# A change to a kernel

A Trainium2 kernel in raw Bass. Each change is traced through the code before it is run; then its result is given, and at the end why.

## The inputs

From the reference program:

~~~python
kernel_name = 'mk_prb_d2_jaxref_r4_0341c4'
~~~

The reference program's inputs, by name, type and shape:

~~~text
L0_attn_hidden_states: float32 [1, 4096, 256]
L0_attn_c_attn_w: float32 [256, 768]
L0_attn_c_attn_b: float32 [768]
L0_attn_c_proj_w: float32 [256, 256]
L0_attn_c_proj_b: float32 [256]
L0_ffn_kernel: bfloat16 [256, 256]
L0_ffn_input_scale: float32 [1]
L0_ffn_kernel_scale: float32 [1]
L0_ffn_bias: bfloat16 [256]
L1_attn_Wqkv: float32 [256, 768]
L1_attn_Wproj: float32 [256, 256]
L1_ffn_n1_w: float32 [256]
L1_ffn_n2_w: float32 [256]
L1_ffn_wq: float32 [256, 256]
L1_ffn_wk: float32 [256, 256]
L1_ffn_wv: float32 [256, 256]
L1_ffn_wo: float32 [256, 256]
L1_ffn_qn_w: float32 [16]
L1_ffn_kn_w: float32 [16]
L1_ffn_gate_w: float32 [4, 256]
L1_ffn_e0_up: float32 [512, 256]
L1_ffn_e0_down: float32 [256, 512]
L1_ffn_e1_w1: float32 [512, 256]
L1_ffn_e1_w2: float32 [512, 256]
L1_ffn_e1_down: float32 [256, 512]
L1_ffn_e2_l1: float32 [512, 256]
L1_ffn_e2_l2: float32 [512, 512]
L1_ffn_e2_l3: float32 [512, 512]
L1_ffn_e2_l4: float32 [256, 512]
L1_ffn_e3_down: float32 [256, 256]
L1_ffn_e3_up: float32 [512, 256]
L1_ffn_e3_out: float32 [256, 512]
~~~

## The kernel

This version passes the check below. Parts that the changes do not touch are left out, as marked.

~~~python
from contextlib import ExitStack
import numpy as np
import concourse.bass as bass
from concourse import mybir
F32 = mybir.dt.float32
BF16 = mybir.dt.bfloat16
F16 = mybir.dt.float16
U32 = mybir.dt.uint32
F32R = mybir.dt.float32r
ALU = mybir.AluOpType
ACT = mybir.ActivationFunctionType
AX = mybir.AxisListType
P = 128
TOKENS, DIM = 4096, 256
HEADS, HEAD_DIM = 16, 16
STRIP = 512
STRIPS = TOKENS // STRIP
BLOCKS = STRIP // P
DC = DIM // P
GROUP = 4
GROUPS = HEADS // GROUP
GCOL = 32
# ... lines 23 to 33 left out
LN_EPS = 1e-5
# ... lines 35 to 37 left out
QK = 2 * DIM
# ... lines 39 to 44 left out
        self.engine, self.sem, self.n = engine, sem, 0
    def then(self, instruction):
        instruction.then_inc(self.sem, 1)
        self.n += 1
    def settle(self):
        self.engine.wait_ge(self.sem, self.n)
def rows_of(dram, strip):
    return dram[strip * STRIP:(strip + 1) * STRIP, :].rearrange("(b p) n -> p b n", p=P)
# ... lines 53 to 55 left out
def products(pe, out_ap, left, right, chunks):
    pairs = [(l, r, c) for c in range(chunks) for l, r in ((0, 0), (0, 1), (1, 0))]
    for n, (l, r, c) in enumerate(pairs):
        m = pe.matmul(out_ap, left(l, c), right(r, c), start=(n == 0), stop=(n == len(pairs) - 1))
    return m
def _build(nc, ctx, d, out):
    pe, dve, act, pool, sp = nc.tensor, nc.vector, nc.scalar, nc.gpsimd, nc.sync
    def sem(name):
        return ctx.enter_context(nc.semaphore(name))
    def sbuf(stack, name, shape, dt=F32):
        return stack.enter_context(nc.sbuf_tensor(name, shape, dt))
    def scratch(name, shape, dt=F32):
        return nc.dram_tensor(name, shape, dt).ap()
    base_d = scratch("base_scratch", (TOKENS, DIM))
    x1_d = scratch("x1_scratch", (TOKENS, DIM))
    xn_d = scratch("xn_scratch", (TOKENS, DIM))
    parts_d = [[scratch(f"parts_scratch{a}_{s}", (QK, TOKENS)) for s in range(2)] for a in range(3)]
# ... lines 73 to 76 left out
    psum = ctx.enter_context(nc.psum_tensor("psum", [P, 8, 512], F32))
    ident = sbuf(ctx, "ident", [P, P])
    tri_query = sbuf(ctx, "tri_query", [P, P], BF16)
    consts_in = sem("consts_in")
    chain, pool_chain = Chain(dve, sem("dve_chain")), Chain(pool, sem("pool_chain"))
    w = {}
    def matrix(stack, name, src, n_in, n_out, first=0):
        shape = [P, n_in // P, n_out - first]
        high, low = sbuf(stack, name + "_high", shape, F32R), sbuf(stack, name + "_low", shape, F32R)
        w[name] = (high, low)
        view = src[:, first:n_out].rearrange("(c p) n -> p c n", p=P)
        return [(view[:, c, :], high[:, c, :], low[:, c, :]) for c in range(n_in // P)]
    def stage_end(finals):
        for engine in (pe, dve, act, pool, sp):
            for last_sem, value in finals:
                engine.wait_ge(last_sem, value)
    def newton(ve, rs, t):
        chain.then(dve.tensor_tensor(t, rs, rs, ALU.mult))
        chain.settle()
        chain.then(dve.tensor_tensor(t, t, ve, ALU.mult))
        chain.settle()
        chain.then(dve.tensor_scalar(t, t, -0.5, 1.5, ALU.mult, ALU.add))
        chain.settle()
        return dve.tensor_tensor(rs, rs, t, ALU.mult)
# ... lines 101 to 103 left out
    mask_k2 = sbuf(sparse_early, "mask_k2", [P, 2, 2 * P * STRIDE - STRIP], F16)
    eye2_h = sbuf(sparse_early, "eye2_h", [P, 2, P], F16)
    tri0_q2 = sbuf(sparse_early, "tri0_q2", [P, 2, P], F16)
    tri0_k2 = sbuf(sparse_early, "tri0_k2", [P, 2, P], F16)
    sparse_halves = ((eye2_h, "c_ident_h"), (mask_k2, "c_mask_k"), (tri0_q2, "c_tri0_q"), (tri0_k2, "c_tri0_k"))
    sparse_masks_in = sem("masks_sparse_in")
    SPARSE_MASKS = 16 * (1 + 2 * len(sparse_halves))
    def load_halves(tile, name, loaded):
        for odd in range(2):
# ... lines 113 to 126 stand in the diff
        qk_done, qk_copied, v_done, v_biased = sem("qk0_done"), sem("qk0_copied"), sem("v0_done"), sem("v0_biased")
        parts_turned, part_high_set, part_low_set = sem("parts0_turned"), sem("part0_high_set"), sem("part0_low_set")
        ones_filled, ones_stored = sem("ones_filled"), sem("ones_stored")
        strided_set, strided_stored = sem("strided_set"), sem("strided_stored")
        gemm8_done, y_copied, summed = sem("gemm8_done"), sem("y_copied"), sem("base_summed")
        stage = [sbuf(st1, f"stage1_{i}", [P, 3 * DIM]) for i in range(DC)]
        bqkv = sbuf(st1, "bqkv0", [P, 3 * DIM])
        bqk_t = sbuf(st1, "bqk_t", [P, QK // P])
        bproj = sbuf(st1, "bproj0", [P, DIM])
# ... lines 136 to 142 stand in the diff
        q8_b = sbuf(st1, "q8_b", [P, DC, STRIP])
        q8_c = sbuf(st1, "q8_c", [P, DC, STRIP])
        q8_x = sbuf(st1, "q8_x", [P, DC, STRIP], BF16)
        xns = [sbuf(st1, f"xn_s{i}", [P, BLOCKS, DIM]) for i in range(2)]
        xt = [(sbuf(st1, f"xt_high{i}", [P, DC, STRIP], F32R), sbuf(st1, f"xt_low{i}", [P, DC, STRIP], F32R)) for i in range(2)]
        xqs = [sbuf(st1, f"xq_s{i}", [P, DC, STRIP], BF16) for i in range(2)]
        qkns = [sbuf(st1, f"qkn_s{i}", [P, BLOCKS, QK]) for i in range(2)]
        ves = [sbuf(st1, f"ve_s{i}", [P, BLOCKS, HEADS * GCOL]) for i in range(2)]
# ... lines 151 to 168 stand in the diff
                              (kraw[:], d["L0_ffn_kernel"].rearrange("(c p) n -> p c n", p=P)),
                              (bias8[:], d["L0_ffn_bias"].partition_broadcast(P)),
                              (scales[:, 0:1], d["L0_ffn_input_scale"].partition_broadcast(P)),
                              (scales[:, 1:2], d["L0_ffn_kernel_scale"].partition_broadcast(P))):
                sp.dma_start(tile, src).then_inc(weights_in, 16)
# ... lines 174 to 213 stand in the diff
            for s in range(STRIPS):
                high_low = xt[s % 2]
                pe.wait_ge(xt_split, s + 1)
                for b in range(BLOCKS):
                    tok = slice(b * P, (b + 1) * P)
                    i = BLOCKS * s + b
                    if i >= 2:
                        pe.wait_ge(qk_copied, i - 1)
                    products(pe, psum[:, 4 + i % 2, :], lambda l, c: high_low[l][:, c, tok],
                             lambda r, c: wqkv[r][:, c, 0:QK], DC).then_inc(qk_done, 1)
                    half = b // 2
                    if b % 2 == 0 and s >= 1:
                        pe.wait_ge(y_copied, 2 * (s - 1) + half + 1)
                    m = products(pe, psum[:, 6 + half, b % 2 * DIM:(b % 2 + 1) * DIM], lambda l, c: high_low[l][:, c, tok],
# ... lines 228 to 247 stand in the diff
                    for b in (2 * half, 2 * half + 1):
                        for c in range(DC):
# ... lines 250 to 255 stand in the diff
                act.activation(small[:, 1, :], small[:, 0, :], ACT.Sqrt).then_inc(rooted, 1)
            def high(s):
                act.wait_ge(turned, s + 1)
# ... lines 259 to 265 stand in the diff
                    act.wait_ge(quantised, n)
                act.activation(q8_c[:, :, 0:width], q8_a[:, :, 0:width], ACT.Square).then_inc(squared, 1)
            def square_nans(n, width):
                act.wait_ge(marked, n + 1)
# ... lines 270 to 320 stand in the diff
                chain.then(newton(ve, rs, t))
                chain.settle()
                if s >= 2:
                    dve.wait_ge(turned, s - 1)
                for b in range(BLOCKS):
                    m = dve.tensor_scalar(xn[:, b, :], x[:, b, :], mv[:, b, 0:1], rs[:, b:b + 1], ALU.subtract, ALU.mult)
                    if b < BLOCKS - 1:
                        chain.then(m)
# ... lines 329 to 339 stand in the diff
                chain.settle()
                chain.then(dve.tensor_tensor(a, a, b, ALU.add))
                chain.settle()
                dve.tensor_tensor(a, a, b, ALU.subtract).then_inc(rounded, 1)
            def find_nans(n, width):
                c = q8_c[:, :, 0:width]
                dve.wait_ge(squared, n + 1)
                dve.tensor_scalar(c, c, FP8_FIRST_NAN ** 2, 3e38, ALU.is_ge, ALU.mult).then_inc(marked, 1)
            def write(n, width, out_tile):
                dve.wait_ge(rounded, n + 1)
# ... lines 350 to 362 stand in the diff
                dve.wait_ge(stage_in[c], 16)
                chain.then(dve.tensor_copy(wqkv[0][:, c, :], stage[c][:]))
                chain.settle()
                dve.tensor_tensor(wqkv[1][:, c, :], stage[c][:], wqkv[0][:, c, :].bitcast(F32), ALU.subtract).then_inc(wqkv_split, 1)
            dve.wait_ge(weights_in, 7 * 16)
# ... lines 368 to 380 stand in the diff
                        dve.wait_ge(v_stored[s % 2], 64 * (s // 2))
                    for i in range(2):
                        b = 2 * half + i
                        dve.tensor_tensor(
# ... lines 385 to 451 stand in the diff
        sparse = jobs == (0,)
        held = 4 if sparse else 8
        loads = 16 * (13 if sparse else 6)
        per_unit = loads + 32
        earlier = 0 if sparse else 4 * (16 * 13 + 32)
        groups = [(a, g) for a in jobs for g in range(GROUPS)]
        units = [(a, g, j if n % 2 == 0 else STRIPS - 1 - j) for n, (a, g) in enumerate(groups) for j in range(STRIPS)]
        sizes = [NSTR // P + 1 if sparse else BLOCKS * (j + 1) for _, _, j in units]
# ... lines 460 to 475 left out
        at = 0
        def emit_tiles(goal):
            nonlocal at
            while at < min(goal, len(ahead)):
                n, tile = ahead[at]
                first_tile = at == 0 or ahead[at - 1][0] != n
# ... lines 482 to 484 left out
                of_unit = at - 4 * (ends[n] - sizes[n])
                if of_unit == 5 and n >= 1:
                    order.append(("hand", n - 1, None))
                at += 1
                if at == 4 * ends[n]:
# ... lines 490 to 513 left out
        with ExitStack() as st:
# ... lines 515 to 556 left out
            def load_keys(queue, group, tokens, loaded):
                a, g = groups[group]
                for odd in range(2):
                    for i, (_, part) in enumerate(TERMS):
                        src = parts_d[a][part][DIM + g * GROUP * HEAD_DIM:DIM + (g + 1) * GROUP * HEAD_DIM, tokens]
                        first_row = odd * HALF + i * HEAD_DIM
                        queue.dma_start(keys[group % 2][first_row:first_row + HEAD_DIM, :, tokens].bitcast(F32),
                                        src.rearrange("(h o e) t -> o e h t", o=2, e=HEAD_DIM)[odd]).then_inc(loaded, 16)
# ... lines 565 to 567 left out
            def load_strided(g):
                for odd in range(2):
                    for i, (_, part) in enumerate(TERMS):
                        src = str_d[part][g * GROUP * HEAD_DIM:(g + 1) * GROUP * HEAD_DIM, :]
                        first_row = odd * HALF + i * HEAD_DIM
                        sp.dma_start(str_keys[g][first_row:first_row + HEAD_DIM, :, :].bitcast(F32),
                                     src.rearrange("(h o e) t -> o e h t", o=2, e=HEAD_DIM)[odd]).then_inc(str_in[g], 16)
                sp.dma_start(str_values[g][:], v_d[0][g].rearrange("(c p e) n -> p c e n", p=P, e=STRIDE)
                             [:, :, STRIDE - 1, :]).then_inc(str_in[g], 16)
            def attend_sp():
                def load_queries(n):
# ... lines 579 to 581 left out
                    for odd in range(2):
                        for i, (part, _) in enumerate(TERMS):
                            src = parts_d[a][part][g * GROUP * HEAD_DIM:(g + 1) * GROUP * HEAD_DIM, j * STRIP:(j + 1) * STRIP]
                            first_row = odd * HALF + i * HEAD_DIM
                            sp.dma_start(queries[n % held][first_row:first_row + HEAD_DIM, :, :].bitcast(F32),
                                         src.rearrange("(h o e) t -> o e h t", o=2, e=HEAD_DIM)[odd]).then_inc(queries_in[n % 8], 16)
                    if sparse:
                        for odd in range(2):
                            for i, (_, part) in enumerate(TERMS):
                                src = parts_d[a][part][DIM + g * GROUP * HEAD_DIM:DIM + (g + 1) * GROUP * HEAD_DIM, j * STRIP:(j + 1) * STRIP]
                                first_row = odd * HALF + i * HEAD_DIM
                                sp.dma_start(keys[n % held][first_row:first_row + HEAD_DIM, :, :].bitcast(F32),
                                             src.rearrange("(h o e) t -> o e h t", o=2, e=HEAD_DIM)[odd]).then_inc(queries_in[n % 8], 16)
                        sp.dma_start(values[n % held][:], v_d[a][g, j * STRIP:(j + 1) * STRIP, :].rearrange("(b p) n -> p b n", p=P)).then_inc(queries_in[n % 8], 16)
                def load_split(i):
                    tiles, loaded, chunks = splits
                    src, high, _ = chunks[i]
                    if i >= 2:
                        sp.wait_ge(split_done, i - 1)
                    sp.dma_start(tiles[i % 2][:, 0:high.shape[1]], src).then_inc(loaded[i % 2], 16)
# ... lines 602 to 615 left out
                for kind, n, what in order:
# ... lines 617 to 626 left out
                    elif kind == "out":
# ... lines 628 to 630 left out
                        sp.dma_start(rows_of(ao_d[a], j)[:, :, cols], aos[n % 2][:]).then_inc(ao_stored[n % 2], 16)
# ... lines 632 to 639 left out
            def attend_pe():
                def rows(h, n):
                    return slice(h % 2 * HALF, h % 2 * HALF + n)
                def add_masks(banks, mask, start, stop):
                    for part in range(2):
                        for odd, bank in banks:
                            own = slice(odd * HALF, (odd + 1) * HALF)
                            addend = mask[own, part, :]
                            if bank.shape[1] > addend.shape[1]:
                                addend = addend.unsqueeze(1).broadcast_to([HALF, BLOCKS, P])
                            m = pe.matmul(bank, eye2[own, part, :], addend, start=start and part == 0, stop=stop and part == 1)
# ... lines 651 to 655 left out
                for kind, n, what in order:
# ... lines 657 to 661 left out
                    if kind in ("tile", "hand", "out"):
                        e = side_at[kind, n, what]
                        bank = psum[:, 5 + e % 3, :]
                        if e >= 3:
                            pe.wait_ge(side_freed, e - 2)
                    if kind == "tile":
# ... lines 668 to 684 left out
                        else:
                            width = (b + 1) * P if kc == j else STRIP
                            m = pe.matmul(bank[:, 0:width], q[rows(h, TROWS), h // 2, b * P:(b + 1) * P],
                                          k[rows(h, TROWS), h // 2, kc * STRIP:kc * STRIP + width], start=True, stop=True)
                        m.then_inc(side_filled, 1)
                    elif kind == "hand":
                        pe.wait_ge(negated, past + n + 1)
                        pe.transpose(bank[0:MROWS * GROUP * BLOCKS, 0:P], neg_parts[n % 2][:].bitcast(F32).rearrange("p o s h b -> p (o s h b)"),
                                     ident[:]).then_inc(side_filled, 1)
                    elif kind == "out":
                        pe.wait_ge(pv_copied, past + n + 1)
                        for b in range(BLOCKS):
                            m = pe.transpose(bank[:, b * P:(b + 1) * P], outs[n % 2][:, b * P:(b + 1) * P], ident[:])
# ... lines 698 to 702 left out
                    elif kind == "score":
# ... lines 704 to 710 left out
                        pair = [psum[:, at2, :], psum[:, at2 + 1, :]]
# ... lines 712 to 729 left out
                        else:
                            add_masks(list(enumerate(pair)), tri0_k2, True, False)
                            for b in range(BLOCKS):
                                at = b * P
# ... lines 734 to 760 left out
            def attend_act():
                if sparse:
                    act.wait_ge(bias_set, 1)
                for n, (a, g, j) in enumerate(units):
                    for c in range(sizes[n]):
# ... lines 766 to 769 left out
                        for half in range(2):
# ... lines 771 to 775 left out
                            act.activation(probs[i % 6][:, :, first_col:STRIP], psum[:, at2:at2 + 2, first_col:STRIP],
                                           ACT.Exp, scale=SCALE, **extra).then_inc(exp_done, 1)
# ... lines 778 to 780 left out
                    act.activation(outs[n % 2][:], psum[:, 4, :], ACT.Copy).then_inc(pv_copied, 1)
            def attend_dve():
# ... lines 783 to 793 left out
                for kind, n, what in order:
                    if kind == "tile":
# ... lines 796 to 800 left out
                        if kc in ("strided", j):
                            width, mask = STRIP, None
# ... lines 803 to 805 left out
                            else:
                                width = (b + 1) * P
# ... lines 808 to 819 left out
                    elif kind == "negate":
# ... lines 821 to 825 left out
                        high = n3[:, :, 0].rearrange("p o h b -> p h o b")
                        low = n3[:, :, 1].rearrange("p o h b -> p h o b")
# ... lines 828 to 832 left out
                        dve.tensor_tensor(low, negs, high.bitcast(F32), ALU.subtract).then_inc(negated, 1)
                    elif kind == "hand":
# ... lines 835 to 838 left out
                        dve.tensor_copy(neg_rows[n % 2][:], psum[0:MROWS * GROUP * BLOCKS, 5 + e % 3, 0:P]).then_inc(side_freed, 1)
                    elif kind == "out":
# ... lines 841 to 843 left out
                        turned = bank.rearrange("p (b h n) -> p b h n", b=BLOCKS, n=GCOL)
# ... lines 845 to 848 left out
                        dve.tensor_tensor(aos[n % 2][:].rearrange("p b (h n) -> p b h n", h=GROUP), turned[:, :, :, 0:HEAD_DIM],
                                          r[:].unsqueeze(3).broadcast_to([P, BLOCKS, GROUP, HEAD_DIM]), ALU.mult).then_inc(side_freed, 1)
            def attend_pool():
                tiles, loaded, chunks = splits
                def load(group):
                    if group == 1:
                        pool.wait_ge(weighed, ends[0])
                    else:
                        pool.wait_ge(weighed, ends[STRIPS * (group - 1) - 1])
                    load_keys(pool, group, slice(0, TOKENS), keys_in[group % 2])
                    load_values(pool, group)
# ... lines 860 to 863 left out
                for i, (src, high, low) in enumerate(chunks):
                    part = tiles[i % 2][:, 0:high.shape[1]]
# ... lines 866 to 868 left out
                    pool.tensor_tensor(low, part, high.bitcast(F32), ALU.subtract).then_inc(split_done, 1)
# ... lines 870 to 883 left out
        chunk for name, src, n_out in (("wproj0", d["L0_attn_c_proj_w"], DIM), ("w_rotary", d["L1_attn_Wqkv"], 3 * DIM),
                                       ("w_moe_qkv", d["moe_qkv"], 3 * DIM))
        for chunk in matrix(middle_early, name, src, DIM, n_out)]), 0)
    with sparse_early, middle_early, ExitStack() as st3:
        weights_in = sem("middle_weights_in")
        base_in, ao_in = ([sem(f"{k}{i}") for i in range(2)] for k in ("base_in", "ao0_in"))
        x1_stored, xn_stored = ([sem(f"{k}{i}") for i in range(2)] for k in ("x1_stored", "xn1_stored"))
        v_stored = [sem(f"v{i}_stored") for i in (1, 2)]
        parts_stored = [sem(f"parts1_{i}_stored") for i in range(2)]
        ones_set = sem("v1_ones_set")
        ao_turned, ao_high_set, ao_split = sem("ao_turned"), sem("ao_high_set"), sem("ao_split")
        x1_done, x1_summed, var_ready, rooted, normed = (
# ... lines 896 to 898 left out
        head_copied, head_squared, head_summed, scaled, heads_ready = (
            sem("head_copied"), sem("head_squared"), sem("head_summed"), sem("heads_scaled"), sem("heads_ready"))
        v_done, v_copied = sem("v1_done"), sem("v1_copied")
        parts_turned, part_high_set, part_low_set = sem("parts1_turned"), sem("part1_high_set"), sem("part1_low_set")
# ... lines 903 to 906 left out
        xs = [sbuf(st3, f"base_in{i}", [P, BLOCKS, DIM]) for i in range(2)]
        aos = [sbuf(st3, f"ao_in{i}", [P, BLOCKS, DIM]) for i in range(2)]
        aot = (sbuf(st3, "aot_high", [P, DC, STRIP], F32R), sbuf(st3, "aot_low", [P, DC, STRIP], F32R))
        xns = [sbuf(st3, f"xn1_s{i}", [P, BLOCKS, DIM]) for i in range(2)]
        hs = sbuf(st3, "h_s", [P, BLOCKS, DIM])
        xts = [(sbuf(st3, f"xt1_high{i}", [P, DC, STRIP], F32R), sbuf(st3, f"xt1_low{i}", [P, DC, STRIP], F32R)) for i in range(2)]
        qkns = [sbuf(st3, f"qkn1_s{i}", [P, BLOCKS, QK]) for i in range(3)]
        ves = [sbuf(st3, f"ve1_s{i}", [P, BLOCKS, HEADS * GCOL]) for i in range(2)]
        st_, mv = sbuf(st3, "ln1_stats", [P, BLOCKS, 6]), sbuf(st3, "ln1_mv", [P, BLOCKS, 2])
# ... lines 916 to 923 left out
        parts = [tuple(sbuf(st3, f"part1_{i}_{k}", [P, QK // P, STRIP], F32R) for k in ("high", "low")) for i in range(2)]
# ... lines 925 to 939 left out
        def pair(kind, n, half):
            at = 2 * (pair_at[kind, n, half] % 2)
            return psum[:, at:at + 2, :]
# ... lines 943 to 950 left out
        def middle_sp():
            def load(s):
                if s >= 2:
                    sp.wait_ge(x1_stored[s % 2], 16 * (s // 2))
                    sp.wait_ge(normed, s - 1)
                sp.dma_start(xs[s % 2][:], rows_of(base_d, s)).then_inc(base_in[s % 2], 16)
                if s >= 2:
                    sp.wait_ge(ao_turned, s - 1)
                sp.dma_start(aos[s % 2][:], rows_of(ao_d[0], s)).then_inc(ao_in[s % 2], 16)
            def store_x(s):
                sp.wait_ge(x1_summed, 2 * (s + 1))
                sp.dma_start(rows_of(x1_d, s), xs[s % 2][:]).then_inc(x1_stored[s % 2], 16)
                sp.wait_ge(normed, s + 1)
                sp.dma_start(rows_of(xn_d, s), xns[s % 2][:]).then_inc(xn_stored[s % 2], 16)
            def store_v(s, a):
                sp.wait_ge(v_copied, 8 * s + 4 * a)
                for g in range(GROUPS):
                    dst = v_d[a][g, s * STRIP:(s + 1) * STRIP, :].rearrange("(b p) n -> p b n", p=P)
                    sp.dma_start(dst, ves[a - 1][:, :, g * GROUP * GCOL:(g + 1) * GROUP * GCOL]).then_inc(v_stored[a - 1], 16)
            def store_parts(s, a):
                k = parts_at[s, a]
                sp.wait_ge(part_low_set, 2 * (k + 1))
                for i in range(2):
                    dst = parts_d[a][i][:, s * STRIP:(s + 1) * STRIP].rearrange("(m p) t -> p m t", p=P)
                    sp.dma_start(dst, parts[k % 2][i][:].bitcast(F32)).then_inc(parts_stored[k % 2], 16)
            load(0)
            for tile, src in ((n1[:], d["L1_ffn_n1_w"].partition_broadcast(P)),
# ... lines 978 to 980 left out
                sp.dma_start(tile, src).then_inc(weights_in, 16)
# ... lines 982 to 994 left out
        def middle_pe():
            def wait_pair(kind, n, half):
                at = pair_at[kind, n, half]
                if at >= 2:
# ... lines 999 to 1003 left out
                    else:
                        pe.wait_ge(part_low_set, 2 * k + which + 1)
# ... lines 1006 to 1010 left out
            def turn_attention(s):
                wait_pair("ao", s, 0)
                pe.wait_ge(ao_in[s % 2], 16 * (s // 2 + 1))
                turn(aos[s % 2], pair("ao", s, 0)).then_inc(ao_turned, 1)
# ... lines 1015 to 1023 left out
            def turn_x(s):
                wait_pair("x", s, 0)
                pe.wait_ge(normed, s + 1)
                turn(xns[s % 2], pair("x", s, 0)).then_inc(x_turned, 1)
                wait_pair("x", s, 1)
                pe.wait_ge(h_ready, s + 1)
                turn(hs, pair("x", s, 1)).then_inc(x_turned, 1)
# ... lines 1031 to 1092 left out
            def root(kind, s):
                at = root_at[kind, s]
                act.wait_ge(var_ready, at + 1)
                which = hsmall if kind == "heads" else small
                act.activation(which[:, 1, :], which[:, 0, :], ACT.Sqrt).then_inc(rooted, 1)
# ... lines 1098 to 1245 left out
                    dve.tensor_tensor(low_part[:, fs, :], pair("parts", k, half), high[:, fs, :].bitcast(F32), ALU.subtract).then_inc(part_low_set, 1)
# ... lines 1247 to 1319 left out
    for tile, src in ((wo[:], d["L1_ffn_wo"].rearrange("(c p) n -> p c n", p=P)[:, :, MASKED:DIM]),
                      (wp[:], d["L1_attn_Wproj"].rearrange("(c p) n -> p c n", p=P)),
                      (n2[:], d["L1_ffn_n2_w"].partition_broadcast(P)), (lower[:], d["c_lower"])):
# ... lines 1323 to 1333 left out
        var_ready, rooted, xf_ready, summed = sem("var2_ready"), sem("rooted2"), sem("xf_ready"), sem("end_summed")
# ... lines 1335 to 1352 left out
        turn_bank = psum[:, 0:2, :]
# ... lines 1354 to 1717 left out
    part = np.arange(P)[:, None]
# ... lines 1719 to 1764 left out
~~~

## The check

Each version is built for the chip and then run in the instruction-level simulator with its race detector on. The run must end, and the outputs must be finite and agree with the reference within bounds. A version can fail by a data race, a semaphore race, a deadlock, NaN or inf, wrong values, a read of memory that it has not written, or a refusal by the build. The simulator fills memory that was never written with NaN and refuses most reads of bytes that still belong to an earlier tile.

## Change 1, to the kernel above

~~~diff
--- before.py
+++ after.py
@@ -113,14 +113,15 @@
             sp.dma_start(tile[odd * HALF:(odd + 1) * HALF, :, :],
                          d[name][:, 0:tile.shape[2]].rearrange("(a r) n -> r a n", r=HALF)).then_inc(loaded, 16)
     with ExitStack() as st1:
-        weights_in, base_stored = sem("embed_weights_in"), [sem(f"base_stored{i}") for i in range(3)]
+        weights_in, base_stored = sem("embed_weights_in"), [sem(f"base_stored{i}") for i in range(4)]
         stage_in = [sem(f"wqkv_in{i}") for i in range(DC)]
-        x_in = [sem(f"x_in{i}") for i in range(3)]
+        x_in = [sem(f"x_in{i}") for i in range(4)]
         v_stored = [sem(f"v0_stored{i}") for i in range(2)]
-        parts_stored = sem("parts0_stored")
+        parts_stored = [sem(f"parts0_{i}_stored") for i in range(2)]
         ones_set, based = sem("v0_ones_set"), sem("based")
         var_ready, rooted, normed = sem("var0_ready"), sem("rooted0"), sem("normed0")
         turned, xt_high_set, xt_split = sem("xn_turned"), sem("xt_high_set"), sem("xt_split")
+        xt_rounded, scaled = sem("fp8_xt_rounded"), sem("fp8_scaled")
         wqkv_split = sem("wqkv_split")
         rounded, squared, marked, nan_squared, quantised = (
             sem("fp8_rounded"), sem("fp8_squared"), sem("fp8_marked"), sem("fp8_nan_squared"), sem("fp8_quantised"))
@@ -136,7 +137,7 @@
         kraw = sbuf(st1, "fp8_w_raw", [P, DC, DIM], BF16)
         bias8 = sbuf(st1, "fp8_bias", [P, DIM], BF16)
         scales = sbuf(st1, "fp8_scales", [P, 2])
-        xs = [sbuf(st1, f"x_in{i}", [P, BLOCKS, DIM]) for i in range(3)]
+        xs = [sbuf(st1, f"x_in{i}", [P, BLOCKS, DIM]) for i in range(4)]
         recip = sbuf(st1, "fp8_recip", [P, 2])
         product8 = sbuf(st1, "fp8_product", [P, 1])
         q8_a = sbuf(st1, "q8_a", [P, DC, STRIP])
@@ -151,18 +152,22 @@
         ys = [sbuf(st1, f"y_s{i}", [P, 2, DIM], BF16) for i in range(2)]
         st_, mv = sbuf(st1, "ln_stats", [P, BLOCKS, 6]), sbuf(st1, "ln_mv", [P, BLOCKS, 2])
         small = sbuf(st1, "ln_small", [P, 4, BLOCKS])
-        part_high, part_low = (sbuf(st1, f"part_0_{k}", [P, QK // P, STRIP], F32R) for k in ("high", "low"))
+        parts = [[sbuf(st1, f"part_0_{k}{i}", [P, QK // P, STRIP], F32R) for k in ("high", "low")] for i in range(2)]
         strided = sbuf(st1, "strided_parts", [P, 2, DC, STRIP // STRIDE])
         ones = sbuf(st1, "ones", [P, MROWS * PAIRS * TOKENS // P])
         wqkv = (sbuf(st1, "wqkv0_high", [P, DC, 3 * DIM], F32R), sbuf(st1, "wqkv0_low", [P, DC, 3 * DIM], F32R))
         kq = sbuf(st1, "fp8_w", [P, DC, DIM], BF16)
-        def pair(n):
-            at = 2 * (n % 2)
-            return psum[:, at:at + 2, :]
+        turn_bank = psum[:, 0:2, :]
+        def part_bank(f):
+            return psum[:, 2 + f % 2, :]
         def embed_sp():
+            def load(n):
+                if n >= 4:
+                    sp.wait_ge(base_stored[n % 4], 16 * (n // 4))
+                sp.dma_start(xs[n % 4][:], rows_of(d["L0_attn_hidden_states"], n)).then_inc(x_in[n % 4], 16)
             for tile, name in ((ident, "c_ident"), (tri_query, "c_tri_query")):
                 sp.dma_start(tile[:], d[name]).then_inc(consts_in, 16)
-            sp.dma_start(xs[0][:], rows_of(d["L0_attn_hidden_states"], 0)).then_inc(x_in[0], 16)
+            load(0)
             for tile, src in ((bqkv[:], d["L0_attn_c_attn_b"].partition_broadcast(P)),
                               (bqk_t[:], d["bias_by_feature"]),
                               (bproj[:], d["L0_attn_c_proj_b"].partition_broadcast(P)),
@@ -174,40 +179,48 @@
             w_view = d["L0_attn_c_attn_w"].rearrange("(c p) n -> p c n", p=P)
             for c in range(DC):
                 sp.dma_start(stage[c][:], w_view[:, c, :]).then_inc(stage_in[c], 16)
+            load(1)
             sp.dma_start(mask_q[:], d["c_mask_q"]).then_inc(sparse_masks_in, 16)
             for tile, name in sparse_halves:
                 load_halves(tile, name, sparse_masks_in)
             sp.wait_ge(ones_filled, 1)
             sp.dma_start(ones_d.rearrange("s g t -> (s g t)").rearrange("(p n) -> p n", p=P), ones[:]).then_inc(ones_stored, 16)
             for s in range(STRIPS):
-                if s + 1 < STRIPS:
-                    n = s + 1
-                    if n >= 3:
-                        sp.wait_ge(base_stored[n % 3], 16 * (n // 3))
-                    sp.dma_start(xs[n % 3][:], rows_of(d["L0_attn_hidden_states"], n)).then_inc(x_in[n % 3], 16)
+                if s + 2 < STRIPS:
+                    load(s + 2)
                 sp.wait_ge(v_biased, 4 * (s + 1))
                 for g in range(GROUPS):
                     dst = v_d[0][g, s * STRIP:(s + 1) * STRIP, :].rearrange("(b p) n -> p b n", p=P)
                     sp.dma_start(dst, ves[s % 2][:, :, g * GROUP * GCOL:(g + 1) * GROUP * GCOL]).then_inc(v_stored[s % 2], 16)
-                sp.wait_ge(part_low_set, 2 * (s + 1))
-                for i, part in enumerate((part_high, part_low)):
-                    dst = parts_d[0][i][:, s * STRIP:(s + 1) * STRIP].rearrange("(m p) t -> p m t", p=P)
-                    sp.dma_start(dst, part[:].bitcast(F32)).then_inc(parts_stored, 16)
+                for half in range(2):
+                    sp.wait_ge(part_low_set, 4 * s + 2 * half + 2)
+                    for i, part in enumerate(parts[s % 2]):
+                        dst = parts_d[0][i][half * DIM:(half + 1) * DIM, s * STRIP:(s + 1) * STRIP].rearrange("(m p) t -> p m t", p=P)
+                        sp.dma_start(dst, part[:, 2 * half:2 * half + 2, :].bitcast(F32)).then_inc(parts_stored[s % 2], 16)
                 sp.wait_ge(strided_set, 2 * (s + 1))
                 for i in range(2):
                     dst = str_d[i][:, s * (STRIP // STRIDE):(s + 1) * (STRIP // STRIDE)].rearrange("(m p) t -> p m t", p=P)
                     sp.dma_start(dst, strided[:, i, :, :]).then_inc(strided_stored, 16)
                 sp.wait_ge(summed, 2 * (s + 1))
-                sp.dma_start(rows_of(base_d, s), xs[s % 3][:]).then_inc(base_stored[s % 3], 16)
+                sp.dma_start(rows_of(base_d, s), xs[s % 4][:]).then_inc(base_stored[s % 4], 16)
         def embed_pe():
             def turn(s):
                 if s >= 1:
-                    pe.wait_ge(part_low_set, 2 * (s - 1) + 1)
+                    pe.wait_ge(xt_split, s)
+                    pe.wait_ge(xt_rounded, s)
                 pe.wait_ge(normed, s + 1)
                 for c in range(DC):
                     for b in range(BLOCKS):
-                        m = pe.transpose(pair(3 * s)[:, c, b * P:(b + 1) * P], xns[s % 2][:, b, c * P:(c + 1) * P], ident[:])
+                        m = pe.transpose(turn_bank[:, c, b * P:(b + 1) * P], xns[s % 2][:, b, c * P:(c + 1) * P], ident[:])
                 m.then_inc(turned, 1)
+            def turn_parts(s, half):
+                pe.wait_ge(qk_copied, BLOCKS * (s + 1))
+                for f in (2 * half, 2 * half + 1):
+                    if 4 * s + f >= 2:
+                        pe.wait_ge(part_low_set, 4 * s + f - 1)
+                    for b in range(BLOCKS):
+                        m = pe.transpose(part_bank(f)[:, b * P:(b + 1) * P], qkns[s % 2][:, b, f * P:(f + 1) * P], ident[:])
+                    m.then_inc(parts_turned, 1)
             pe.wait_ge(consts_in, 2 * 16)
             turn(0)
             pe.wait_ge(wqkv_split, DC)
@@ -228,20 +241,9 @@
                                  lambda r, c: wqkv[r][:, c, QK:QK + DIM], DC)
                     if b % 2 == 1:
                         m.then_inc(v_done, 1)
-                for half in range(2):
-                    n = 3 * s + 1 + half
-                    if half == 0 and s >= 1:
-                        pe.wait_ge(part_low_set, 2 * s)
-                    if half == 1:
-                        pe.wait_ge(xt_split, s + 1)
-                    pe.wait_ge(qk_copied, BLOCKS * (s + 1))
-                    for i in range(2):
-                        f = 2 * half + i
-                        for b in range(BLOCKS):
-                            m = pe.transpose(pair(n)[:, i, b * P:(b + 1) * P], qkns[s % 2][:, b, f * P:(f + 1) * P], ident[:])
-                    m.then_inc(parts_turned, 1)
                 if s + 1 < STRIPS:
                     turn(s + 1)
+                turn_parts(s, 0)
                 pe.wait_ge(quantised, s + 2)
                 for half in range(2):
                     pe.wait_ge(v_biased, 4 * s + 2 * half + 2)
@@ -250,6 +252,7 @@
                             m = pe.matmul(psum[:, 6 + half, b % 2 * DIM:(b % 2 + 1) * DIM], xqs[s % 2][:, c, b * P:(b + 1) * P],
                                           kq[:, c, :], start=(c == 0), stop=(c == DC - 1))
                     m.then_inc(gemm8_done, 1)
+                turn_parts(s, 1)
         def embed_act():
             def root(s):
                 act.wait_ge(var_ready, s + 1)
@@ -259,7 +262,23 @@
                 if s >= 2:
                     act.wait_ge(v_done, 2 * (s - 1))
                     act.wait_ge(rounded, s)
-                act.activation(xt[s % 2][0][:], pair(3 * s), ACT.Copy).then_inc(xt_high_set, 1)
+                act.activation(xt[s % 2][0][:], turn_bank, ACT.Copy).then_inc(xt_high_set, 1)
+            def round_xt(s):
+                act.wait_ge(turned, s + 1)
+                if s >= 1:
+                    act.wait_ge(scaled, s)
+                act.activation(q8_x[:], turn_bank, ACT.Copy).then_inc(xt_rounded, 1)
+            def scale_xt(s):
+                act.wait_ge(xt_rounded, s + 1)
+                act.wait_ge(quantised, s + 1)
+                act.activation(q8_a[:], q8_x[:], ACT.Copy, scale=recip[:, 0:1]).then_inc(scaled, 1)
+            def high_parts(s, half):
+                for f in (2 * half, 2 * half + 1):
+                    act.wait_ge(parts_turned, 4 * s + f + 1)
+                    if f == 0 and s >= 2:
+                        act.wait_ge(parts_stored[s % 2], 64 * (s // 2))
+                        act.wait_ge(strided_set, 2 * (s - 1))
+                    act.activation(parts[s % 2][0][:, f, :], part_bank(f), ACT.Identity, bias=bqk_t[:, f:f + 1]).then_inc(part_high_set, 1)
             def square(n, width):
                 act.wait_ge(rounded, n + 1)
                 if n >= 1:
@@ -270,51 +289,50 @@
                 act.activation(q8_c[:, :, 0:width], q8_c[:, :, 0:width], ACT.Square).then_inc(nan_squared, 1)
             root(0)
             high(0)
+            round_xt(0)
             square(0, DIM)
             square_nans(0, DIM)
             act.wait_ge(weights_in, 7 * 16)
+            scale_xt(0)
             for s in range(STRIPS):
                 for b in range(BLOCKS):
                     i = BLOCKS * s + b
                     act.wait_ge(qk_done, i + 1)
                     if b == 0 and s >= 2:
-                        act.wait_ge(parts_turned, 2 * (s - 1))
+                        act.wait_ge(parts_turned, 4 * (s - 1))
                     act.activation(qkns[s % 2][:, b, :], psum[:, 4 + i % 2, :], ACT.Copy).then_inc(qk_copied, 1)
                     if b == 1:
                         square(s + 1, STRIP)
-                        if s + 1 < STRIPS:
-                            root(s + 1)
-                    if b == 2:
-                        square_nans(s + 1, STRIP)
-                if s >= 1:
-                    act.wait_ge(parts_stored, 32 * s)
-                    act.wait_ge(strided_set, 2 * s)
-                for half in range(2):
-                    act.wait_ge(parts_turned, 2 * s + half + 1)
-                    for i in range(2):
-                        f = 2 * half + i
-                        act.activation(part_high[:, f, :], pair(3 * s + 1 + half)[:, i, :], ACT.Identity,
-                                       bias=bqk_t[:, f:f + 1]).then_inc(part_high_set, 1)
+                    if b == 2 and s + 1 < STRIPS:
+                        root(s + 1)
+                square_nans(s + 1, STRIP)
                 if s + 1 < STRIPS:
                     high(s + 1)
+                high_parts(s, 0)
+                if s + 1 < STRIPS:
+                    round_xt(s + 1)
+                    scale_xt(s + 1)
                 for half in range(2):
                     act.wait_ge(gemm8_done, 2 * s + half + 1)
                     if s >= 1:
                         act.wait_ge(summed, 2 * (s - 1) + half + 1)
                     act.activation(ys[half][:].rearrange("p b n -> p (b n)"), psum[:, 6 + half, :], ACT.Copy,
                                    scale=product8[:, 0:1]).then_inc(y_copied, 1)
+                high_parts(s, 1)
         def embed_dve():
             ve, sd, rs, t = (small[:, i, :] for i in range(4))
+            def moments(s):
+                x = xs[s % 4]
+                dve.wait_ge(x_in[s % 4], 16 * (s // 4 + 1))
+                for b in range(BLOCKS):
+                    chain.then(dve.bn_stats(st_[:, b, :], x[:, b, :]))
+                chain.settle()
+                for b in range(BLOCKS):
+                    chain.then(dve.bn_aggr(mv[:, b, :], st_[:, b, :]))
+                chain.settle()
+                dve.tensor_scalar(ve, mv[:, :, 1], LN_EPS, None, ALU.add).then_inc(var_ready, 1)
             def norm(s):
-                x, xn = xs[s % 3], xns[s % 2]
-                dve.wait_ge(x_in[s % 3], 16 * (s // 3 + 1))
-                for b in range(BLOCKS):
-                    chain.then(dve.bn_stats(st_[:, b, :], x[:, b, :]))
-                chain.settle()
-                for b in range(BLOCKS):
-                    chain.then(dve.bn_aggr(mv[:, b, :], st_[:, b, :]))
-                chain.settle()
-                dve.tensor_scalar(ve, mv[:, :, 1], LN_EPS, None, ALU.add).then_inc(var_ready, 1)
+                x, xn = xs[s % 4], xns[s % 2]
                 dve.wait_ge(rooted, s + 1)
                 chain.then(dve.reciprocal(rs, sd))
                 chain.settle()
@@ -329,11 +347,9 @@
                 m.then_inc(normed, 1)
             def low(s):
                 dve.wait_ge(xt_high_set, s + 1)
-                dve.tensor_tensor(xt[s % 2][1][:], pair(3 * s), xt[s % 2][0][:].bitcast(F32), ALU.subtract).then_inc(xt_split, 1)
-            def round_fp8(n, src, scale_column, width):
+                dve.tensor_tensor(xt[s % 2][1][:], turn_bank, xt[s % 2][0][:].bitcast(F32), ALU.subtract).then_inc(xt_split, 1)
+            def round_fp8(width):
                 a, b = q8_a[:, :, 0:width], q8_b[:, :, 0:width]
-                chain.then(dve.tensor_scalar(a, src, recip[:, scale_column:scale_column + 1], None, ALU.mult))
-                chain.settle()
                 chain.then(dve.tensor_scalar(b.bitcast(U32), a.bitcast(U32), 0x7F800000, None, ALU.bitwise_and))
                 chain.settle()
                 chain.then(dve.tensor_scalar(b, b, 2.0 ** -6, 1.5 * 2.0 ** 20, ALU.max, ALU.mult))
@@ -350,13 +366,16 @@
                 dve.wait_ge(nan_squared, n + 1)
                 dve.scalar_tensor_tensor(out=out_tile, in0=q8_c[:, :, 0:width], scalar=0.0, in1=q8_a[:, :, 0:width],
                                          op0=ALU.mult, op1=ALU.add).then_inc(quantised, 1)
-            def quantise(s):
-                high, lo = xt[s % 2]
-                dve.wait_ge(xt_split, s + 1)
-                chain.then(dve.tensor_tensor(q8_x[:], high[:].bitcast(F32), lo[:].bitcast(F32), ALU.add))
-                chain.settle()
-                dve.wait_ge(quantised, s + 1)
-                round_fp8(s + 1, q8_x[:], 0, STRIP)
+            def low_parts(s, half):
+                for f in (2 * half, 2 * half + 1):
+                    dve.wait_ge(part_high_set, 4 * s + f + 1)
+                    if f == 0 and s >= 2:
+                        dve.wait_ge(parts_stored[s % 2], 64 * (s // 2))
+                        dve.wait_ge(strided_set, 2 * (s - 1))
+                    high, low_part = parts[s % 2]
+                    dve.scalar_tensor_tensor(out=low_part[:, f, :], in0=part_bank(f), scalar=bqk_t[:, f:f + 1],
+                                             in1=high[:, f, :].bitcast(F32), op0=ALU.add, op1=ALU.subtract).then_inc(part_low_set, 1)
+            moments(0)
             norm(0)
             low(0)
             for c in range(DC):
@@ -368,13 +387,23 @@
             chain.then(dve.tensor_tensor(product8[:], scales[:, 0:1], scales[:, 1:2], ALU.mult))
             chain.then(dve.reciprocal(recip[:], scales[:]))
             chain.settle()
-            round_fp8(0, kraw[:], 1, DIM)
+            chain.then(dve.tensor_scalar(q8_a[:, :, 0:DIM], kraw[:], recip[:, 1:2], None, ALU.mult))
+            chain.settle()
+            round_fp8(DIM)
             find_nans(0, DIM)
             write(0, DIM, kq[:])
-            quantise(0)
             dve.wait_ge(ones_set, 2)
             for s in range(STRIPS):
                 vt = ves[s % 2]
+                dve.wait_ge(scaled, s + 1)
+                round_fp8(STRIP)
+                if s >= 1:
+                    low_parts(s - 1, 1)
+                if s + 1 < STRIPS:
+                    moments(s + 1)
+                find_nans(s + 1, STRIP)
+                if s + 1 < STRIPS:
+                    norm(s + 1)
                 for half in range(2):
                     dve.wait_ge(v_done, 2 * s + half + 1)
                     if half == 0 and s >= 2:
@@ -385,67 +414,54 @@
                             vt[:, b, :].rearrange("p (h n) -> p h n", n=GCOL)[:, :, 0:HEAD_DIM],
                             psum[:, 6 + half, i * DIM:(i + 1) * DIM].rearrange("p (h n) -> p h n", n=HEAD_DIM),
                             bqkv[:, QK:QK + DIM].rearrange("p (h n) -> p h n", n=HEAD_DIM), ALU.add).then_inc(v_biased, 1)
-                    if half == 0:
-                        if s + 1 < STRIPS:
-                            norm(s + 1)
-                        find_nans(s + 1, STRIP)
                 if s >= 2:
                     dve.wait_ge(gemm8_done, 2 * (s - 1))
                 write(s + 1, STRIP, xqs[s % 2][:])
-                for half in range(2):
-                    for i in range(2):
-                        f = 2 * half + i
-                        dve.wait_ge(part_high_set, 4 * s + f + 1)
-                        if half == 0 and i == 0 and s >= 1:
-                            dve.wait_ge(parts_stored, 32 * s)
-                            dve.wait_ge(strided_set, 2 * s)
-                        m = dve.scalar_tensor_tensor(out=part_low[:, f, :], in0=pair(3 * s + 1 + half)[:, i, :], scalar=bqk_t[:, f:f + 1],
-                                                     in1=part_high[:, f, :].bitcast(F32), op0=ALU.add, op1=ALU.subtract)
-                    m.then_inc(part_low_set, 1)
                 if s + 1 < STRIPS:
                     low(s + 1)
-                for half in range(2):
-                    y = ys[half]
-                    dve.wait_ge(y_copied, 2 * s + half + 1)
-                    chain.then(dve.tensor_tensor(y[:], y[:], bias8[:].unsqueeze(1).broadcast_to([P, 2, DIM]), ALU.add))
-                    chain.settle()
-                    dve.wait_ge(based, s + 1)
-                    x_half = xs[s % 3][:, 2 * half:2 * half + 2, :]
-                    dve.tensor_tensor(x_half, x_half, y[:], ALU.add).then_inc(summed, 1)
-                if s + 1 < STRIPS:
-                    quantise(s + 1)
+                low_parts(s, 0)
+            low_parts(STRIPS - 1, 1)
         def embed_pool():
             pool.memset(ones[:], 1.0).then_inc(ones_filled, 1)
             for tile in ves:
                 pool.memset(tile[:], 1.0).then_inc(ones_set, 1)
             def base(s):
                 pool.wait_ge(normed, s + 1)
-                x = xs[s % 3]
+                x = xs[s % 4]
                 for b in range(BLOCKS):
                     m = pool.tensor_tensor(x[:, b, :], x[:, b, :], bproj[:], ALU.add)
                 m.then_inc(based, 1)
             def take_strided(s):
-                pool.wait_ge(part_low_set, 2 * (s + 1))
+                pool.wait_ge(part_low_set, 4 * (s + 1))
                 pool.wait_ge(part_high_set, 4 * (s + 1))
                 if s >= 1:
                     pool.wait_ge(strided_stored, 32 * s)
-                for i, part in enumerate((part_high, part_low)):
+                for i, part in enumerate(parts[s % 2]):
                     pool.tensor_copy(strided[:, i, :, :], part[:, DC:2 * DC, STRIDE - 1::STRIDE].bitcast(F32)).then_inc(strided_set, 1)
+            def add_product(s):
+                pool.wait_ge(based, s + 1)
+                for half in range(2):
+                    y, x_half = ys[half], xs[s % 4][:, 2 * half:2 * half + 2, :]
+                    pool.wait_ge(y_copied, 2 * s + half + 1)
+                    pool_chain.then(pool.tensor_tensor(y[:], y[:], bias8[:].unsqueeze(1).broadcast_to([P, 2, DIM]), ALU.add))
+                    pool_chain.settle()
+                    pool.tensor_tensor(x_half, x_half, y[:], ALU.add).then_inc(summed, 1)
             pool.wait_ge(weights_in, 7 * 16)
             base(0)
             for s in range(STRIPS):
                 if s + 1 < STRIPS:
                     base(s + 1)
+                add_product(s)
                 take_strided(s)
         embed_sp()
         embed_pe()
         embed_act()
         embed_dve()
         embed_pool()
-        stage_end([(gemm8_done, 2 * STRIPS), (y_copied, 2 * STRIPS), (summed, 2 * STRIPS), (part_low_set, 2 * STRIPS), (ones_stored, 16),
+        stage_end([(gemm8_done, 2 * STRIPS), (y_copied, 2 * STRIPS), (summed, 2 * STRIPS), (part_low_set, 4 * STRIPS), (ones_stored, 16),
                    (strided_set, 2 * STRIPS), (strided_stored, 32 * STRIPS), (sparse_masks_in, SPARSE_MASKS),
-                   (v_stored[0], 64 * 4), (v_stored[1], 64 * 4), (parts_stored, 32 * STRIPS),
-                   (base_stored[0], 16 * 3), (base_stored[1], 16 * 3), (base_stored[2], 16 * 2)])
+                   (v_stored[0], 64 * 4), (v_stored[1], 64 * 4), (parts_stored[0], 64 * 4), (parts_stored[1], 64 * 4)]
+                  + [(base_stored[i], 16 * 2) for i in range(4)])
     queries_in, ao_stored = [sem(f"queries_in{i}") for i in range(8)], [sem(f"aos_stored{i}") for i in range(2)]
     pv_copied, negated = sem("pv_copied"), sem("negated")
     def attend(jobs, stage, splits, past):
~~~

### Trace

1. Hunks in order.
- Semaphores: `base_stored` and `x_in` grow to 4, `parts_stored` becomes a pair, and `xt_rounded` and `scaled` are new.
- `xs` grows to 4 tiles.
- `parts` becomes two high/low sets. `pair(n)` gives way to `turn_bank` (banks 0-1) and `part_bank(f)` (banks 2-3).
- SP: `load(n)` runs two strips ahead, and parts are stored by halves.
- PE: `turn` has new waits. `turn_parts` runs per feature chunk, half 0 before and half 1 after the fp8 product.
- ACT: `round_xt`, `scale_xt` and `high_parts` are new. `root` and `square_nans` move.
- DVE: `moments` is split from `norm`, `low_parts` is new, `quantise` is gone, and the order changes.
- Pool: `add_product` is taken over from DVE.
- `stage_end`: counts change.

2. Space. The growth is 4096 bytes (xs) plus 2·4·512·4 = 16384 bytes (parts), per partition. Printed st1 tiles: xs 16384, q8_a/b/c 12288, q8_x 2048, xns 8192, xt 16384, xqs 4096, qkns 16384, ves 16384, ys 2048, parts 32768, wqkv 12288, stage 6144, and the rest about 10 KB. That is near 155 KB. The masks depend on left-out constants, but the room up to about 208 KiB is wide. The total semaphore count cannot be formed; five are added.

3. xs ring. `load(4)` at s=2 waits `base_stored[0] >= 16`, met by the store ending strip 0. `load(7)` at s=5 waits `base_stored[3] >= 16`, from strip 3. `x_in[n % 4]` is waited at 16·(n//4+1): strip 5 gives 32. Each slot is stored twice, so `16 * 2` in `stage_end` matches.

4. Parts ring. Strip s issues four DMAs of 16, so 64 on `parts_stored[s%2]`. ACT and DVE at s=2 wait 64, at s=6 wait 192 (strips 0, 2, 4). The final count is 256 = `64 * 4`. No later DMA on that semaphore can fill the count, since strip s's stores need strip s's low parts. Pool's read of the old set is covered by `strided_set >= 2 * (s - 1)`: s=2 gives 2, both copies of strip 0. SP's half store waits `4 * s + 2 * half + 2`, and the low part has waited for its high part. The destination slice has 256 rows, so m=2, matching `part[:, 2*half:2*half+2, :]`.

5. Part banks. For s=1, f=0, `part_low_set >= 3` means strip 0's f=2 was read from bank 2. f=1 waits 4, for bank 3. f=2 waits 5, which is f=0 of the same strip. ACT's read precedes DVE's through `part_high_set`, so PE writes after both. ACT on f=1 (bank 3) beside DVE on f=0 (bank 2) uses different banks. `qkns[s%2]` at s=2 waits `parts_turned >= 4`, all of strip 0.

6. Turn bank. PE overwrites it after `xt_split >= s` and `xt_rounded >= s`, so both final readers are covered. Does anything order `round_xt` with `low`? `round_xt(0)` waits only `turned >= 1` and follows `high(0)` on ACT; `low(0)` waits `xt_high_set >= 1`. Both read banks 0-1 with no order between them. They touch the same bytes but are both reads. The Trainium skill's PSUM page says two engines on one bank and quadrant collide on silicon, reads included. As a data race in the usual sense, two reads do not conflict. Whether this detector counts such a pair is not shown, so the risk stays open.

7. The fp8 chain. Is `recip` written before ACT reads it? `scale_xt(0)` waits `quantised >= 1`, which DVE raises after settling the reciprocal. Overwriting `q8_a` at strip s waits `quantised >= s + 1`, the write that last read it. `q8_x` is rewritten after `scaled >= s` and read after `xt_rounded >= s + 1`. DVE rounds after `scaled >= s + 1`; `rounded` becomes s+2, as `square(s+1)` wants. `square` writes `q8_c` after `quantised >= s+1`. The last trip s=7 needs `rounded` 9, and 1+8 is 9. PE wants `quantised >= 9`, also met.

8. Values. `q8_x` was bf16(high+low) and is now bf16 of the fp32 transposed value, equal up to the split's residue. The scale as a `[P,1]` operand on `ACT.Copy` is the form already used with `product8`, and one fp32 multiply equals the old one. The weight still uses `recip[:, 1:2]`, written out separately.

9. LayerNorm scratch. `moments(s+1)` rewrites `mv` and `ve`. `norm(s)` read `mv` last, but `low(s)` has since waited `xt_high_set >= s+1`, which needs `turned`, which needs `normed`. `sd` is rewritten by `root(s+1)` after `var_ready`, well after the reciprocal settled.

10. `xt` reuse: `high(s)` waits `v_done >= 2*(s-1)`, so strip s-2's matmuls are over. DVE no longer reads `xt` for quantising, so no reader is missed. `low` follows `xt_high_set`.

11. Pool. `add_product(s)` waits `based >= s+1` before touching x, and `y_copied` per half; the chain is settled between the bias add and the sum. All operands are SBUF. ACT rewrites `ys[half]` after `summed >= 2*(s-1)+half+1`. SP stores after `summed >= 2*(s+1)`. `pool_chain` counts its own instructions, so later stages continue from its value.

12. Deadlock, middle trip s=3. DVE waits `scaled >= 4` (ACT, end of trip 2, needing `quantised >= 4` from DVE trip 2). `low_parts(2,1)` needs `high_parts(2,1)`, which needs PE `turn_parts(2,1)`, after gemm8 of strip 2 and `part_low_set >= 9`, raised by `low_parts(2,0)` at DVE trip 2's end. ACT copies b=1 before `square(4)`, so PE's b=3 wait on `qk_copied >= 14` is met. `norm(4)` needs `root(4)` at b=2, whose `qk_done` 15 needs `y_copied >= 5`, ACT trip 2. PE `turn(4)` needs `normed` 5 and `xt_rounded` 4, both available. `turn_parts(3,0)` wants `part_low_set >= 11`, given by `low_parts(2,1)`.

13. Pool and SP in the same cycle. `high_parts(3,0)` needs strip 1 stored and taken; pool's trip 1 needs `y_copied` 4, ACT trip 1. SP trip 1 waits low parts 8, raised in DVE trip 2. `moments(4)` needs `load(4)`, at SP trip 2, after `summed` 4. All lie earlier.

14. Ends. Trip 0 skips `low_parts(-1,1)`; the call after the loop gives `part_low_set` 32, equal to `4 * STRIPS`. `load(1)` precedes the `ones_filled` wait, SP's first, so nothing holds it back.

15. Weighing. Every buffer rotation and count closes. The riskiest new access is ACT's second read of `turn_bank`: against the next PE write it is closed by `pe.wait_ge(xt_rounded, s)`, while beside DVE's read in `low` it is left unordered. If the check treats two reads of a bank as a conflict, a data race would be met first, in strip 0. Otherwise a pass is expected, which is the likelier forecast.

Verdict before the run: it passes the check (chance of passing: 70 in 100).

### Result

The version failed with a data race.

~~~text
PsumBankConflict: PSUM bank conflict (core 0): DVE READ(psum) and the earlier Activation READ(psum) both use PSUM bank 0, partitions 0-31, and nothing orders them: the earlier instruction is Activation instruction #3 and engine DVE is only synchronized with Activation instructions through #2.
Prior Instruction I-1002 : ACT Activation wait:S[xn_turned]>=1 out=[dt.bfloat16@q8_x_set:[[1024, 128], [1, 1024]]] in=[dt.float32@psum_set:[[4096, 128], [1, 1024]], 0, 1, 0] func=ActivationFunctionType.Copy  update:S[fp8_xt_rounded]++1
Current Instruction I-1353 : DVE TensorTensor wait:S[xt_high_set]>=1 out=[dt.float32r@xt_low0_set:[[1024, 128], [1, 1024]]] in=[dt.float32@psum_set:[[4096, 128], [1, 1024]], dt.float32@xt_high0_set:[[1024, 128], [1, 1024]]] op=AluOpType.subtract  update:S[xt_split]++1
~~~

## Trying a fix

Step 6 found this fault: Activation #3 is `round_xt(0)`, and DVE in `low(0)` is synchronized only through #2, `high(0)`, by `xt_high_set`. A repair can order the two bank 0 reads; `low` waiting for `xt_rounded` does so for every strip.

~~~diff
--- before.py
+++ after.py
@@ -348,4 +348,5 @@
             def low(s):
                 dve.wait_ge(xt_high_set, s + 1)
+                dve.wait_ge(xt_rounded, s + 1)
                 dve.tensor_tensor(xt[s % 2][1][:], turn_bank, xt[s % 2][0][:].bitcast(F32), ALU.subtract).then_inc(xt_split, 1)
             def round_fp8(width):
~~~

ACT now finishes both reads of `turn_bank` before DVE's, and PE's next write still follows all three. The new risk is a cycle: `low(s + 1)` waits for `round_xt(s + 1)`, behind `high_parts(s, 0)`. That needs `part_low_set` of at most 4 * s, raised by `low_parts(s - 1, 1)` earlier in the same DVE trip, so no cycle forms. A second fault hidden behind strip 0 is the remaining doubt; a pass is likely. Chance of passing: 87 in 100.

The patched version passed the check.

The run confirms that ordering DVE's read after both ScalarE reads clears the report and that no second fault stood behind it; the patched version was not run on a chip. This cures the fault and keeps every part of the change. It gives up an overlap: `low(s + 1)` can no longer start before `high_parts(s, 0)` is through on ScalarE. The printed code shows no other place that needs the wait.

## Why change 1 failed

The PSUM page of the Trainium skill gives the rule: two engines may not use one bank in the same 32-partition quadrant at once, reads against reads included. Before the change, `high` held the one ScalarE read of the transposed activations, and `xt_high_set` put it ahead of `low`.

On a chip, overlap of these reads raises `PSUM_COLLISION` and mostly returns wrong data, by the same page. Whether they overlap in a given run is timing (not run).

The trace in hindsight. Step 6 found the exact pair and then let it go: "As a data race in the usual sense, two reads do not conflict. Whether this detector counts such a pair is not shown". It had just cited the skill's rule that reads against reads collide, and the run reports such a pair as a PSUM bank conflict. The missing order was certain on every schedule, since `low` waited only for `xt_high_set` and `round_xt` only for `turned` and `scaled`, and none of these covers the other read. Step 15 named this access the riskiest but still forecast a pass; it should have forecast the failure.

The kernel before the change had no such second reader: `quantise` rebuilt the value from the SBUF halves `high` and `lo`, not from PSUM.

Step 5 is right that ACT on bank 3 beside DVE on bank 2 is clear.

To carry over. When a second ScalarE reader of a PSUM bank is added, check that it is ordered, one way or the other, against every VectorE access to that bank in the same quadrant. A semaphore raised by the first ScalarE read does not cover the second, and two reads can collide too.
